# A change to a kernel

A Trainium2 kernel in Tile for eight cores. Each change is traced through the code before it is run; then its result is given, and at the end why.

## The inputs

From the reference program:

~~~python
kernel_name = 'mk_seq_postln_d1_jaxref_r8_a663a2'
~~~

The reference program's inputs, by name, type and shape, before any split over the cores:

~~~text
L0_attn_x: bfloat16 [1, 2048, 256]
L0_attn_Wq: bfloat16 [256, 256]
L0_attn_Wkv_down: bfloat16 [256, 64]
L0_attn_Wk_up: bfloat16 [64, 256]
L0_attn_Wv_up: bfloat16 [64, 256]
L0_ffn_gate_w: bfloat16 [16, 256]
L0_ffn_w1: bfloat16 [16, 176, 256]
L0_ffn_w2: bfloat16 [16, 256, 176]
L0_ffn_w3: bfloat16 [16, 176, 256]
L0_ffn_sw1: bfloat16 [352, 256]
L0_ffn_sw2: bfloat16 [256, 352]
L0_ffn_sw3: bfloat16 [352, 256]
~~~

## The kernel

This version passes the check below.

~~~python
import numpy as np
import ml_dtypes
import concourse.bass as bass
import concourse.tile as tile
from concourse import mybir
BF = mybir.dt.bfloat16
F32 = mybir.dt.float32
FR = mybir.dt.float32r
U32 = mybir.dt.uint32
ACT = mybir.ActivationFunctionType
ALU = mybir.AluOpType
ALL = [list(range(8))]
AXES = ("core_a", "core_b", "hbm")
SHIFT = 80.0
def input_shard_spec():
    return {
        "L0_attn_Wq": (None, AXES),
        "L0_attn_Wk_up": (None, AXES),
        "L0_attn_Wv_up": (None, AXES),
        "L0_ffn_w1": (AXES, None, None),
        "L0_ffn_w2": (AXES, None, None),
        "L0_ffn_w3": (AXES, None, None),
        "L0_ffn_sw1": (AXES, None),
        "L0_ffn_sw2": (None, AXES),
        "L0_ffn_sw3": (AXES, None),
    }
def _rope_table():
    freqs = 1.0 / 10000.0 ** (np.arange(0, 12, 2, dtype=np.float32) / 12)
    emb = np.arange(2048, dtype=np.float32)[:, None] * freqs[None, :].astype(np.float32)
    c, s = np.cos(emb), np.sin(emb)
    t = np.zeros((2048, 32), np.float32)
    t[:, :4] = 1.0
    t[:, 4:16:2] = c
    t[:, 5:16:2] = c
    t[:, 18:24] = -s
    t[:, 26:32] = s
    return np.ascontiguousarray(t.reshape(16, 128, 32).transpose(1, 0, 2))
def _selectors():
    e = np.zeros((3, 8, 128), np.int64)
    for r in range(8):
        e[0, r], e[1, r] = r, 8 + r
        e[2, r, 0:48], e[2, r, 48:96], e[2, r, 96:128] = r, 8 + r, 16
    e = e.reshape(-1)
    return (e[None, :] == np.arange(17)[:, None]).astype(ml_dtypes.bfloat16)
def kernel(tc, ins, outs):
    nc = tc.nc
    x = ins["L0_attn_x"]
    out = outs[0].rearrange("b s d -> (b s) d")
    xf = x.rearrange("b s d -> (b s) d")
    rope_d = nc.inline_tensor(_rope_table(), name="ropetab")
    sel_d = nc.inline_tensor(_selectors(), name="seltab")
    g_dram = [nc.dram_tensor(f"g_dram{i}", [16, n], BF) for i, n in enumerate((128, 64))]
    with (
        tc.sbuf_pool(name="const", bufs=1) as cp,
        tc.sbuf_pool(name="work", bufs=2) as wp,
        tc.sbuf_pool(name="pbuf", bufs=8) as ppool,
        tc.psum_pool(name="ps_s", bufs=3) as ps_s,
        tc.psum_pool(name="ps_o", bufs=2) as ps_o,
        tc.psum_pool(name="ps_m", bufs=2) as ps_m,
        tc.psum_pool(name="ps_y", bufs=1) as ps_y,
        tc.manual_schedule(engines={mybir.EngineType.PE, mybir.EngineType.Activation, mybir.EngineType.SP, mybir.EngineType.Pool, mybir.EngineType.DVE}),
    ):
        xT = cp.tile([128, 2, 2048], BF, name="xT")
        wd = cp.tile([128, 2, 64], BF, name="wd")
        nc.sync.dma_start(out=wd[:], in_=ins["L0_attn_Wkv_down"].rearrange("(h p) l -> p h l", p=128))
        wu = cp.tile([64, 64], BF, name="wu")
        nc.sync.dma_start(out=wu[:, 0:32], in_=ins["L0_attn_Wk_up"][:, :])
        nc.sync.dma_start(out=wu[:, 32:64], in_=ins["L0_attn_Wv_up"][:, :])
        wall = cp.tile([128, 2, 96], BF, name="wall")
        wlo = cp.tile([128, 2, 64], BF, name="wlo")
        nc.sync.dma_start_transpose(out=xT[:, :, 0:512], in_=xf[0:512, :])
        nc.scalar.dma_start(out=wall[:, :, 0:32], in_=ins["L0_attn_Wq"].rearrange("(h p) c -> p h c", p=128))
        rope = cp.tile([128, 16, 32], F32, name="rope")
        nc.sync.dma_start(out=rope[:, 0:4, :], in_=rope_d[:, 0:4, :])
        nc.sync.dma_start_transpose(out=xT[:, :, 512:1024], in_=xf[512:1024, :])
        nc.sync.dma_start(out=rope[:, 4:16, :], in_=rope_d[:, 4:16, :])
        for j in (2, 3):
            nc.sync.dma_start_transpose(out=xT[:, :, 512 * j:512 * j + 512], in_=xf[512 * j:512 * j + 512, :])
        nat = {}
        for nm, snm in (("w1", "sw1"), ("w3", "sw3")):
            t = cp.tile([128, 3, 256], BF, name=nm + "n")
            tl = cp.tile([12, 256], BF, name=nm + "l")
            w = ins["L0_ffn_" + nm]
            sh = ins["L0_ffn_" + snm]
            nc.sync.dma_start(out=t[:, 0:2, :], in_=w[:, 0:128, :].rearrange("e p d -> p e d"))
            nc.sync.dma_start(out=t[0:48, 2, :], in_=w[0, 128:176, :])
            nc.sync.dma_start(out=t[48:96, 2, :], in_=w[1, 128:176, :])
            nc.sync.dma_start(out=t[96:128, 2, :], in_=sh[0:32, :])
            nc.sync.dma_start(out=tl[:], in_=sh[32:44, :])
            nat[nm] = (t, tl)
        w2n = cp.tile([128, 2, 396], BF, name="w2n")
        for h in range(2):
            src = ins["L0_ffn_w2"][:, 128 * h:128 * h + 128, :].rearrange("e p i -> p e i")
            nc.sync.dma_start(out=w2n[:, h, 0:256].rearrange("p (e i) -> p e i", e=2), in_=src[:, :, 0:128])
            nc.sync.dma_start(out=w2n[:, h, 256:352].rearrange("p (e i) -> p e i", e=2), in_=src[:, :, 128:176])
        nc.sync.dma_start(out=w2n[:, :, 352:396], in_=ins["L0_ffn_sw2"].rearrange("(h p) i -> p h i", p=128))
        gw = cp.tile([16, 256], BF, name="gw")
        nc.sync.dma_start(out=gw[:], in_=ins["L0_ffn_gate_w"][:, :])
        pid = nc.sync.partition_id()
        xo = [cp.tile([n, 256], BF, name=f"xo{i}") for i, n in enumerate((128, 64, 64))]
        for t, (t0, n) in zip(xo, ((0, 128), (1024, 64), (1536, 64))):
            v = xf[t0:t0 + 8 * n, :].rearrange("(r p) d -> r p d", r=8)
            nc.sync.dma_start(out=t[:], in_=v[bass.ds(pid, 1)].rearrange("o p d -> (o p) d"))
        sel = cp.tile([17, 3072], BF, name="sel")
        nc.sync.dma_start(out=sel[:], in_=sel_d[:, :])
        idb = cp.tile([128, 128], BF, name="idb")
        idf = cp.tile([128, 128], F32, name="idf")
        nc.gpsimd.memset(idb[:], 1.0)
        nc.gpsimd.affine_select(idb[:], idb[:], pattern=[[-1, 128]], compare_op=ALU.is_equal, fill=0.0, base=0, channel_multiplier=1)
        qk = cp.tile([128, 16, 4, 64], BF, name="qk")
        nc.gpsimd.memset(qk[:, :, :, 48:64], 0.0)
        nc.gpsimd.memset(qk[:, :, 0:2, 48:49], -SHIFT)
        nc.gpsimd.memset(qk[:, :, 2:4, 48:50], 1.0)
        va = cp.tile([128, 16, 98], FR, name="va")
        vz = cp.tile([128, 49], F32, name="vz")
        nc.gpsimd.memset(vz[:], 0.0)
        nc.gpsimd.memset(vz[:, 16:17], 1.0)
        for h in range(2):
            nc.gpsimd.tensor_copy(va[:, :, 49 * h + 16:49 * h + 49], vz[:, 16:49].unsqueeze(1).broadcast_to([128, 16, 33]))
        nc.gpsimd.tensor_copy(idf[:], idb[:])
        iota = cp.tile([128, 16], F32, name="iota")
        nc.gpsimd.iota(iota[:], pattern=[[1, 16]], base=0, channel_multiplier=0, allow_small_or_imprecise_dtypes=True)
        mhalf = cp.tile([128, 1], F32, name="mhalf")
        nc.gpsimd.memset(mhalf[:], -0.5)
        gt = cp.tile([17, 64], BF, name="gt")
        gb = [cp.tile([128, 3, 8, n], BF, name=f"gb{i}") for i, n in enumerate((128, 64))]
        for i in range(2):
            nc.gpsimd.memset(gb[i][96:128, 2], 0.5)
        def fold_weights():
            pd = ps_m.tile([64, 256], BF, name="pd", tag="m")
            for h in range(2):
                nc.tensor.transpose(pd[:, 128 * h:128 * h + 128], wd[:, h, :], idb[:])
            wdT = cp.tile([64, 256], BF, name="wdT")
            nc.vector.tensor_copy(wdT[:], pd[:])
            pf = ps_m.tile([128, 2, 64], F32, name="pf", tag="m")
            for h in range(2):
                nc.tensor.matmul(pf[:, h, :], wdT[:, 128 * h:128 * h + 128], wu[:], start=True, stop=True)
            nc.vector.tensor_copy(wall[:, :, 32:96], pf[:])
            nc.vector.tensor_tensor(wlo[:], pf[:], wall[:, :, 32:96], ALU.subtract)
        pending = []
        def flush():
            todo = pending[:]
            pending.clear()
            for fn in todo:
                fn()
        qT = cp.tile([128, 2048], BF, name="qT")
        kT = cp.tile([128, 2048], BF, name="kT")
        def qkv(j):
            js = slice(4 * j, 4 * j + 4)
            pq = ps_m.tile([128, 4, 96], F32, name="pq", tag="m")
            for i in range(4):
                for h in range(2):
                    xt = xT[:, h, 512 * j + 128 * i:512 * j + 128 * i + 128]
                    nc.tensor.matmul(pq[:, i, :], xt, wall[:, h, :], start=h == 0, stop=False)
                    nc.tensor.matmul(pq[:, i, 32:96], xt, wlo[:, h, :], start=False, stop=h == 1)
            nc.scalar.copy(va[:, js, :].rearrange("p t (h c) -> p t h c", h=2)[:, :, :, 0:16], pq[:, :, 64:96].rearrange("p t (h c) -> p t h c", h=2))
            pending.append(lambda: rotate(j, pq))
        def rotate(j, pq):
            js = slice(4 * j, 4 * j + 4)
            src = pq[:, :, 0:64].rearrange("p t (h c) -> p t h c", h=4)
            a = wp.tile([128, 4, 4, 16], F32, name="ra")
            b = wp.tile([128, 4, 4, 16], F32, name="rb")
            tab = rope[:, js, :].unsqueeze(2)
            nc.vector.tensor_tensor(a[:], src, tab[:, :, :, 0:16].broadcast_to([128, 4, 4, 16]), ALU.mult)
            nc.vector.tensor_tensor(b[:, :, :, 0::2], src[:, :, :, 1::2], tab[:, :, :, 16:24].broadcast_to([128, 4, 4, 8]), ALU.mult)
            nc.vector.tensor_tensor(b[:, :, :, 1::2], src[:, :, :, 0::2], tab[:, :, :, 24:32].broadcast_to([128, 4, 4, 8]), ALU.mult)
            nc.vector.tensor_tensor(a[:], a[:], b[:], ALU.add)
            nc.vector.tensor_copy(qk[:, js, :, 0:16], a[:])
            nc.vector.tensor_tensor(qk[:, js, 0:2, 16:32], a[:, :, 0:2, :], qk[:, js, 0:2, 0:16], ALU.subtract)
            nc.vector.tensor_tensor(qk[:, js, 2:4, 32:48], a[:, :, 2:4, :], qk[:, js, 2:4, 0:16], ALU.subtract)
            dup = nc.scalar.copy if j == 0 else nc.vector.tensor_copy
            dup(qk[:, js, 0:2, 32:48], qk[:, js, 0:2, 0:16])
            dup(qk[:, js, 2:4, 16:32], qk[:, js, 2:4, 0:16])
        def qk_turn(j):
            pr = ps_m.tile([128, 2, 512], BF, name="pr", tag="m")
            for s in (1, 0):
                for i in range(4):
                    nc.tensor.transpose(pr[:, s, 128 * i:128 * i + 128], qk[:, 4 * j + i, 2 * s:2 * s + 2].rearrange("p h c -> p (h c)"), idb[:])
            def evac():
                nc.vector.tensor_copy(kT[:, 512 * j:512 * j + 512], pr[:, 1, :])
                (nc.scalar.copy if j == 0 else nc.vector.tensor_copy)(qT[:, 512 * j:512 * j + 512], pr[:, 0, :])
            pending.append(evac)
        o_send = [cp.tile([n, 8, 34], F32, name=f"o_send{i}") for i, n in enumerate((128, 64, 64))]
        o_recv = [cp.tile([n, 8, 34], F32, name=f"o_recv{i}") for i, n in enumerate((128, 64, 64))]
        class Block:
            def __init__(self, j):
                self.j = j
                self.groups = [[(4 * j + 1, 0, 384, 128), (4 * j + 3, 384, 128, 384)], [(4 * j + 2, 0, 256, 256)]]
                self.groups += [[(kb, 0, 512, 0)] for kb in range(4 * j, -1, -1)]
                self.count = [0, 0]
                self.total = 2 * (4 * j + 4)
                self.po = None
            def scores(self, g):
                j = self.j
                width = sum(s[2] for s in g)
                s_ps = [ps_s.tile([128, 512], F32, name="s_ps", tag="s") for _ in range(2)]
                for kb, off, w, qo in g:
                    for h in range(2):
                        nc.tensor.matmul(
                            s_ps[h][:, off:off + w],
                            kT[64 * h:64 * h + 50, 128 * kb:128 * kb + 128],
                            qT[64 * h:64 * h + 50, 512 * j + qo:512 * j + 512],
                            start=True, stop=True, tile_position=(64 * h, 0),
                        )
                ps = []
                for h in range(2):
                    p_sb = ppool.tile([128, 512], FR, name="p_sb", tag="p")
                    nc.scalar.activation(p_sb[:, 0:width], s_ps[h][:, 0:width], ACT.Exp, scale=0.25)
                    for kb, off, w, qo in g:
                        if kb >= 4 * j:
                            seg = p_sb[:, off:off + 128]
                            nc.gpsimd.affine_select(seg, seg, pattern=[[1, 128]], compare_op=ALU.is_ge, fill=0.0, base=0, channel_multiplier=-1)
                    ps.append(p_sb)
                return ps
            def values(self, g, ps):
                if self.po is None:
                    self.po = [ps_o.tile([49, 512], F32, name="po", tag="o") for _ in range(2)]
                for kb, off, w, qo in g:
                    for h in range(2):
                        for z in range(2):
                            nc.tensor.matmul(
                                self.po[z][:, qo:512],
                                va[64 * z:64 * z + 64, kb, 17 * h:17 * h + 49],
                                ps[h][64 * z:64 * z + 64, off:off + w],
                                start=self.count[z] == 0, stop=self.count[z] == self.total - 1,
                                tile_position=(64 * z, 0), skip_group_check=True,
                            )
                            self.count[z] += 1
            def evacuate(self):
                self.oa = wp.tile([49, 512], F32, name="oa")
                ob = wp.tile([49, 512], F32, name="ob")
                nc.scalar.copy(self.oa[:], self.po[0][:])
                nc.vector.tensor_copy(ob[:], self.po[1][:])
                self.ob = ob
                if self.j < 3:
                    pending.append(lambda: nc.vector.tensor_tensor(self.oa[:], self.oa[:], ob[:], ALU.add))
            def turn(self):
                j = self.j
                n = 128 if j < 2 else 64
                m = 512 // n
                ot = ps_m.tile([n, m, 64], F32, name="ot", tag="m")
                for i in range(m):
                    if j < 3:
                        nc.tensor.transpose(ot[:, i, 0:49], self.oa[:, n * i:n * i + n], idf[0:49, 0:49])
                    else:
                        for k, t in enumerate((self.oa, self.ob)):
                            nc.tensor.matmul(ot[:, i, 0:49], t[:, n * i:n * i + n], idf[0:49, 0:49], start=k == 0, stop=k == 1)
                dst = o_send[max(j - 1, 0)][:, (4 * j if j < 2 else 0):(4 * j + 4 if j < 2 else 8), :].rearrange("p s (h c) -> p s h c", h=2)
                src = ot[:].rearrange("p s (h c) -> p s h c", h=2)[:, :, :, 0:17]
                pending.append(lambda: nc.vector.tensor_copy(dst, src))
        def exchange(i):
            with tc.collective(replica_groups=ALL, shared_outs=[o_recv[i][:]], sems=1) as cc:
                (recv,) = cc.sems
                inc = cc.remote_dma_broadcast_einops(o_recv[i][:], o_send[i][:], remote_sem=recv, rearrange="R p S f -> S p R f")
                cc.wait_inc(recv, inc, acquire=[o_recv[i][:]])
        s13 = cp.tile([128, 2, 2, 396], BF, name="s13")
        s2 = cp.tile([128, 3, 256], BF, name="s2")
        s2l = cp.tile([12, 256], BF, name="s2l")
        w13 = cp.tile([128, 8, 2, 2, 396], BF, name="w13")
        w2T = cp.tile([128, 8, 3, 256], BF, name="w2T")
        w2L = cp.tile([96, 256], BF, name="w2L")
        gT = cp.tile([128, 2, 16], BF, name="gT")
        w13L = cp.tile([128, 2, 2, 8, 12], BF, name="w13L")
        def turn_w13(k):
            t, tl = nat[("w1", "w3")[k]]
            pw = ps_m.tile([128, 2, 512], BF, name="pw", tag="m")
            for h in range(2):
                for c in range(3):
                    nc.tensor.transpose(pw[:, h, 128 * c:128 * c + 128], t[:, c, 128 * h:128 * h + 128], idb[:])
                nc.tensor.transpose(pw[:, h, 384:396], tl[:, 128 * h:128 * h + 128], idb[0:12, 0:12])
            pending.append(lambda: nc.vector.tensor_copy(s13[:, k], pw[:, :, 0:396]))
        def turn_w2():
            pw = ps_m.tile([128, 4, 256], BF, name="pw2", tag="m")
            for h in range(2):
                for c in range(3):
                    nc.tensor.transpose(pw[:, c, 128 * h:128 * h + 128], w2n[:, h, 128 * c:128 * c + 128], idb[:])
                nc.tensor.transpose(pw[0:12, 3, 128 * h:128 * h + 128], w2n[:, h, 384:396], idb[:])
            pending.append(lambda: nc.vector.tensor_copy(s2[:], pw[:, 0:3, :]))
            pending.append(lambda: nc.vector.tensor_copy(s2l[:], pw[0:12, 3, :]))
        def gather_w2():
            pg = ps_m.tile([128, 2, 16], BF, name="pg", tag="m")
            for h in range(2):
                nc.tensor.transpose(pg[:, h, :], gw[:, 128 * h:128 * h + 128], idb[0:16, 0:16])
            nc.vector.tensor_copy(gT[:], pg[:])
            with tc.collective(replica_groups=ALL, shared_outs=[w2T[:], w2L[:]], sems=1) as cc:
                (recv,) = cc.sems
                inc = cc.remote_dma_broadcast_einops(w2T[:].rearrange("p r c d -> p r (c d)"), s2[:].rearrange("p c d -> p (c d)"), remote_sem=recv, repeat="R p f -> S p R f")
                inc += cc.remote_dma_broadcast_einops(w2L[:], s2l[:], remote_sem=recv, repeat="R p f -> S (R p) f")
                cc.wait_inc(recv, inc, acquire=[w2T[:], w2L[:]])
        def gather_w13():
            with tc.collective(replica_groups=ALL, shared_outs=[w13[:]], sems=1) as cc:
                (recv,) = cc.sems
                inc = cc.remote_dma_broadcast_einops(w13[:].rearrange("p r a h c -> p r (a h c)"), s13[:].rearrange("p a h c -> p (a h c)"), remote_sem=recv, repeat="R p f -> S p R f")
                cc.wait_inc(recv, inc, acquire=[w13[:]])
        def leftover_w13():
            nc.gpsimd.tensor_copy(w13L[:], w13[:, :, :, :, 384:396].rearrange("p r k h c -> p k h r c"))
        def layernorm(dst, src, n, later=False):
            st = wp.tile([128, 6], F32, name="st")
            nc.vector.bn_stats(st[0:n], src)
            mv = wp.tile([128, 2], F32, name="mv")
            nc.vector.bn_aggr(mv[0:n], st[0:n])
            ve = wp.tile([128, 1], F32, name="ve")
            nc.vector.tensor_scalar(ve[0:n], mv[0:n, 1:2], 1e-5, None, ALU.add)
            rs = wp.tile([128, 1], F32, name="rs")
            nc.gpsimd.tensor_tensor(rs[0:n], ve[0:n], mhalf[0:n], ALU.pow)
            fin = lambda: nc.vector.tensor_scalar(dst, src, mv[0:n, 0:1], rs[0:n], ALU.subtract, ALU.mult)
            pending.append(fin) if later else fin()
        def w13c(k, c, h):
            return w13[:, c % 8, k, h, 128 * (c // 8):128 * (c // 8) + 128] if c < 24 else w13L[:, k, h].rearrange("p r c -> p (r c)")
        class Piece:
            def __init__(self, i):
                self.i, self.n = i, (128, 64, 64)[i]
                n = self.n
                self.base = (0, 1024, 1536)[i]
                self.x1 = cp.tile([n, 256], F32, name=f"x1_{i}")
                self.xh = cp.tile([128, 2, n], BF, name=f"xh_{i}")
                self.hT = cp.tile([128, 25, n], BF, name=f"hT_{i}")
                self.fs = cp.tile([n, 256], BF, name=f"fs_{i}")
                self.fr = cp.tile([n, 8, 256], BF, name=f"fr_{i}")
                self.y = None
            def norm(self):
                n, i = self.n, self.i
                o = o_recv[i][:].rearrange("p r (h c) -> p r h c", h=2)
                rl = wp.tile([n, 8, 2, 1], F32, name=f"rl{i}", bufs=1)
                nc.vector.reciprocal(rl[:], o[:, :, :, 16:17])
                xr = wp.tile([n, 256], F32, name=f"xr{i}", bufs=1)
                nc.vector.tensor_tensor(xr[:].rearrange("p (r h c) -> p r h c", r=8, h=2), o[:, :, :, 0:16], rl[:].broadcast_to([n, 8, 2, 16]), ALU.mult)
                nc.vector.tensor_tensor(xr[:], xr[:], xo[i][:], ALU.add)
                layernorm(self.x1[:], xr[:], n, True)
            def turn(self):
                n = self.n
                px = ps_m.tile([128, 2, 128], F32, name="px", tag="m")
                for h in range(2):
                    nc.tensor.transpose(px[:, h, 0:n], self.x1[:, 128 * h:128 * h + 128], idf[0:n, 0:n])
                self.xl = wp.tile([128, 2, n], BF, name=f"xl{self.i}", bufs=1)
                def evac():
                    nc.vector.tensor_copy(self.xh[:], px[:, :, 0:n])
                    nc.vector.tensor_tensor(self.xl[:], px[:, :, 0:n], self.xh[:], ALU.subtract)
                pending.append(evac)
            def gate(self):
                n, i = self.n, self.i
                pl = ps_m.tile([n, 16], F32, name="pl", tag="m")
                k = 0
                for t in (self.xh, self.xl):
                    for h in range(2):
                        nc.tensor.matmul(pl[:], t[:, h, :], gT[:, h, :], start=k == 0, stop=k == 3)
                        k += 1
                pending.append(lambda: self.pick(pl))
            def pick(self, pl):
                n, i = self.n, self.i
                lg = wp.tile([n, 16], F32, name=f"lg{i}", bufs=1)
                nc.vector.tensor_copy(lg[:], pl[:])
                m8 = wp.tile([n, 8], F32, name=f"m8{i}", bufs=1)
                i8 = wp.tile([n, 8], U32, name=f"i8{i}", bufs=1)
                nc.vector.max(m8[:], lg[:])
                nm = wp.tile([n, 1], F32, name=f"nm{i}", bufs=1)
                nc.vector.tensor_scalar(nm[:], m8[:, 0:1], -1.0, None, ALU.mult)
                nc.vector.max_index(i8[:], m8[:], lg[:])
                self.eg = wp.tile([n, 16], F32, name=f"eg{i}", bufs=1)
                self.se = wp.tile([n, 1], F32, name=f"se{i}", bufs=1)
                fi = wp.tile([n, 2], F32, name=f"fi{i}", bufs=1)
                nc.vector.tensor_copy(fi[:], i8[:, 0:2])
                self.mk = wp.tile([n, 16], F32, name=f"mk{i}", bufs=1)
                nc.vector.tensor_scalar(self.mk[:], iota[0:n], fi[:, 0:1], None, ALU.is_equal)
                nc.vector.scalar_tensor_tensor(self.mk[:], iota[0:n], fi[:, 1:2], self.mk[:], ALU.is_equal, ALU.add)
                self.lg, self.nm = lg, nm
            def gate_exp(self):
                n, i = self.n, self.i
                nc.scalar.activation(self.eg[:], self.lg[:], ACT.Exp, bias=self.nm[:], accum_out=self.se[:])
                pending.append(self.gates)
            def gates(self):
                n, i = self.n, self.i
                re = wp.tile([n, 1], F32, name=f"re{i}", bufs=1)
                nc.vector.reciprocal(re[:], self.se[:])
                nc.vector.tensor_scalar(self.mk[:], self.mk[:], re[:], 0.5, ALU.mult, ALU.mult)
                self.g = wp.tile([n, 17], BF, name=f"g{i}", bufs=1)
                nc.vector.memset(self.g[:, 16:17], 0.5)
                nc.vector.tensor_tensor(self.g[:, 0:16].rearrange("p (w r) -> p r w", w=2), self.eg[:].rearrange("p (r w) -> p r w", w=2), self.mk[:].rearrange("p (r w) -> p r w", w=2), ALU.mult)
            def gate_turn(self):
                n, i = self.n, self.i
                pgt = ps_m.tile([17, n], BF, name="pgt", tag="m")
                nc.tensor.transpose(pgt[:], self.g[:], idb[0:n, 0:n])
                pending.append(lambda: nc.vector.tensor_copy(gt[:], pgt[:]) if i == 2 else self.spread(pgt))
            def spread(self, pgt):
                n, i = self.n, self.i
                gs = wp.tile([16, n], BF, name=f"gs{i}", bufs=1)
                nc.vector.tensor_copy(gs[:], pgt[0:16, :])
                nc.sync.dma_start(out=g_dram[i][:, :], in_=gs[:])
                gd = g_dram[i][:, :].rearrange("(w r) t -> w r t", w=2)
                nc.sync.dma_start(out=gb[i][:, 0:2], in_=gd.unsqueeze(0).broadcast_to([128, 2, 8, n]))
                for w in range(2):
                    nc.sync.dma_start(out=gb[i][48 * w:48 * w + 48, 2], in_=gd[w].unsqueeze(0).broadcast_to([48, 8, n]))
            def spread_pe(self, z):
                n = self.n
                pg = ps_m.tile([128, 8, n], F32, name="pgb", tag="m")
                for c in range(8):
                    nc.tensor.matmul(pg[:, c, :], sel[:, 128 * (8 * z + c):128 * (8 * z + c) + 128], gt[:], start=True, stop=True)
                hT = self.hT[:, 8 * z:8 * z + 8, :]
                pending.append(lambda: nc.vector.tensor_tensor(hT, hT, pg[:], ALU.mult))
            def up(self, cs, tail):
                n, i = self.n, self.i
                per = (512 if tail else 256) // n
                m = 96 if cs[0] == 24 else 128
                nn = len(cs)
                if tail:
                    u1 = ps_s.tile([128, per, n], F32, name="u1", tag="s")[0:m, 0:nn]
                    u3 = ps_o.tile([128, per, n], F32, name="u3", tag="o")[0:m, 0:nn]
                else:
                    u = ps_m.tile([128, 2, per, n], F32, name="u", tag="m")
                    u1, u3 = u[0:m, 0, 0:nn], u[0:m, 1, 0:nn]
                for k, u in ((0, u1), (1, u3)):
                    for c in cs:
                        for h in range(2):
                            nc.tensor.matmul(u[:, c - cs[0], :], w13c(k, c, h), self.xh[:, h, :], start=h == 0, stop=h == 1)
                hT = self.hT[0:m, cs[0]:cs[0] + nn, :]
                th = wp.tile([128, per, n], BF, name=f"th{tail}{i}", bufs=2)[0:m, 0:nn]
                nc.scalar.activation(th, u1, ACT.Tanh, scale=0.5)
                if tail:
                    t3 = wp.tile([128, per, n], BF, name=f"t3{i}", bufs=2)[0:m, 0:nn]
                    nc.scalar.copy(t3, u3)
                    u3 = t3
                uu = wp.tile([128, per, n], BF, name=f"uu{tail}{i}", bufs=2)[0:m, 0:nn]
                def combine():
                    nc.vector.scalar_tensor_tensor(uu, th, 1.0, u1, ALU.add, ALU.mult)
                    if m == 96:
                        nc.vector.scalar_tensor_tensor(hT, uu, 0.5, u3, ALU.mult, ALU.mult)
                    else:
                        nc.vector.tensor_tensor(hT, uu, u3, ALU.mult)
                pending.append(combine)
            def weigh(self, z):
                sl = slice(8 * z, 8 * z + 8)
                g = gb[self.i][:, z]
                hT = self.hT[:, sl, :]
                (nc.gpsimd if self.i == 0 else nc.vector).tensor_tensor(hT, hT, g, ALU.mult)
            def down(self, z):
                n, i = self.n, self.i
                last_c = 23
                self.first = self.y is None
                if self.y is None:
                    shape = [128, 256] if n == 128 else [128, 2, n]
                    self.y = ps_y.tile(shape, F32, name="y", tag="y")
                for c in (range(8 * z, 8 * z + 8) if z < 3 else [24]):
                    hT = self.hT[:, c, :] if c < 24 else self.hT[0:96, c, :]
                    self.first = self.first and c == 24
                    w2 = w2T[:, c % 8, c // 8, :] if c < 24 else w2L[:]
                    if n == 128:
                        nc.tensor.matmul(self.y[:], hT, w2, start=self.first, stop=c == last_c)
                    else:
                        for h in range(2):
                            nc.tensor.matmul(self.y[:, h, :], w2[:, 128 * h:128 * h + 128], hT, start=self.first and h == 0, stop=c == last_c and h == 1, skip_group_check=True)
            def close(self):
                n, i = self.n, self.i
                y = self.y
                if n == 64:
                    ys = wp.tile([128, 2, n], F32, name=f"ys{i}", bufs=1)
                    nc.scalar.copy(ys[:], y[:])
                    y = ps_m.tile([n, 256], F32, name="yt", tag="m")
                    for h in range(2):
                        nc.tensor.transpose(y[:, 128 * h:128 * h + 128], ys[:, h, :], idf[:])
                x2 = wp.tile([n, 256], F32, name=f"x2{i}", bufs=1)
                nc.vector.tensor_tensor(x2[:], self.x1[:], y[:], ALU.add)
                layernorm(self.fs[:], x2[:], n)
            def publish(self):
                n, i = self.n, self.i
                with tc.collective(replica_groups=ALL, shared_outs=[self.fr[:]], sems=1) as cc:
                    (recv,) = cc.sems
                    inc = cc.remote_dma_broadcast_einops(self.fr[:], self.fs[:], remote_sem=recv, repeat="R p f -> S p R f")
                    cc.wait_inc(recv, inc, acquire=[self.fr[:]])
                nc.sync.dma_start(out=out[self.base:self.base + 8 * n, :].rearrange("(r p) d -> p r d", r=8), in_=self.fr[:])
        P = [Piece(i) for i in range(3)]
        blocks = [Block(j) for j in range(4)]
        steps = [(bl, g) for bl in blocks for g in bl.groups]
        last = {}
        for n, (bl, g) in enumerate(steps):
            last[bl.j] = n
        chain, bulk = [], []
        def add(step, fn, *a):
            chain.append((step, fn, a))
        def add_chain(p, step, gap):
            add(step, p.turn)
            add(step + 1, p.gate)
            add(step + 1 + gap, p.gate_exp)
            add(step + 2 + 2 * gap, p.gate_turn)
        def hand_over(i):
            blocks[i + 1].turn()
            exchange(i)
            P[i].norm()
        add(0, turn_w13, 0)
        add(0, qk_turn, 1)
        add(1, turn_w13, 1)
        add(2, turn_w2)
        add(3, qkv, 2)
        add(3, gather_w13)
        add(3, blocks[0].turn)
        add(6, qk_turn, 2)
        add(8, qkv, 3)
        add(last[1] + 2, blocks[1].turn)
        add(last[1] + 2, exchange, 0)
        add(last[1] + 2, qk_turn, 3)
        add(last[1] + 3, gather_w2)
        add(last[1] + 5, P[0].norm)
        add(last[1] + 9, P[0].turn)
        add(last[1] + 10, P[0].gate)
        add(last[1] + 12, P[0].gate_exp)
        add(last[1] + 13, leftover_w13)
        add(last[1] + 14, P[0].gate_turn)
        add(last[2] + 2, blocks[2].turn)
        add(last[2] + 2, exchange, 1)
        add(last[2] + 6, P[1].norm)
        add(last[2] + 9, P[1].turn)
        add(last[2] + 10, P[1].gate)
        add(last[2] + 12, P[1].gate_exp)
        add(last[2] + 14, P[1].gate_turn)
        early = 6
        for b in range(early):
            bulk.append((last[1] + 11, P[0].up, ([2 * b, 2 * b + 1], False)))
        def pop(step, k):
            for _ in range(k):
                flush()
                for q in (chain, bulk)[0:2 if step % 2 == 0 else 1]:
                    if q and q[0][0] <= step:
                        _, fn, a = q.pop(0)
                        fn(*a)
                        break
        def do(fn, *a):
            flush()
            fn(*a)
        fold_weights()
        do(qkv, 0)
        do(qkv, 1)
        rot1 = pending.pop()
        do(qk_turn, 0)
        flush()
        pending.append(rot1)
        LOOK = 2
        ready = {}
        for n in range(LOOK):
            ready[n] = steps[n][0].scores(steps[n][1])
        for n, (bl, g) in enumerate(steps):
            if n + LOOK < len(steps):
                pop(n, 1)
                ready[n + LOOK] = steps[n + LOOK][0].scores(steps[n + LOOK][1])
            pop(n, 1 if n < 3 else 0)
            bl.values(g, ready.pop(n))
            if n == last[bl.j]:
                bl.evacuate()
        flush()
        print("LEFT", len(chain), len(bulk))
        while chain or bulk:
            pop(10 ** 6, 1)
        o, q, p = P
        rest = list(range(2 * early, 24))
        ups = [rest[k:k + 4] for k in range(0, len(rest), 4)]
        do(o.up, ups[0], True)
        do(blocks[3].turn)
        do(exchange, 2)
        for cs in ups[1:]:
            do(o.up, cs, True)
        do(o.up, [24], True)
        for z in range(3):
            do(o.weigh, z)
        do(q.up, list(range(0, 8)), True)
        do(p.norm)
        do(q.up, list(range(8, 16)), True)
        do(o.down, 3)
        do(o.down, 0)
        do(q.up, list(range(16, 24)), True)
        do(p.turn)
        do(o.down, 1)
        do(p.gate)
        do(q.up, [24], True)
        do(p.up, list(range(0, 8)), True)
        do(p.gate_exp)
        do(o.down, 2)
        do(o.close)
        do(p.up, list(range(8, 16)), True)
        do(p.gate_turn)
        for z in range(3):
            do(q.weigh, z)
        do(p.up, list(range(16, 24)), True)
        do(q.down, 3)
        for z in range(3):
            do(q.down, z)
        do(p.up, [24], True)
        do(p.spread_pe, 0)
        do(q.close)
        do(p.spread_pe, 1)
        do(p.spread_pe, 2)
        do(p.down, 3)
        for z in range(3):
            do(p.down, z)
        do(o.publish)
        do(q.publish)
        do(p.close)
        p.publish()
~~~

## The check

Each version is built for the chip and then run in the instruction-level simulator with its race detector on. The run must end, and the outputs must be finite and agree with the reference within bounds. A version can fail by a data race, a semaphore race, a deadlock, NaN or inf, wrong values, a read of memory that it has not written, or a refusal by the build. The simulator fills memory that was never written with NaN and refuses most reads of bytes that still belong to an earlier tile. Tile gives a tile its slot at its first write; tiles of one tag take their slots in the order in which the code first writes them, while other ready work may be reordered; a deadlock over slots is found when the kernel is built.

## Change 1, to the kernel above

~~~diff
--- before.py
+++ after.py
@@ -64,8 +64,8 @@
         wd = cp.tile([128, 2, 64], BF, name="wd")
         nc.sync.dma_start(out=wd[:], in_=ins["L0_attn_Wkv_down"].rearrange("(h p) l -> p h l", p=128))
         wu = cp.tile([64, 64], BF, name="wu")
-        nc.sync.dma_start(out=wu[:, 0:32], in_=ins["L0_attn_Wk_up"][:, :])
-        nc.sync.dma_start(out=wu[:, 32:64], in_=ins["L0_attn_Wv_up"][:, :])
+        nc.scalar.dma_start(out=wu[:, 0:32], in_=ins["L0_attn_Wk_up"][:, :])
+        nc.scalar.dma_start(out=wu[:, 32:64], in_=ins["L0_attn_Wv_up"][:, :])
         wall = cp.tile([128, 2, 96], BF, name="wall")
         wlo = cp.tile([128, 2, 64], BF, name="wlo")
         nc.sync.dma_start_transpose(out=xT[:, :, 0:512], in_=xf[0:512, :])
@@ -126,15 +126,24 @@
         gb = [cp.tile([128, 3, 8, n], BF, name=f"gb{i}") for i, n in enumerate((128, 64))]
         for i in range(2):
             nc.gpsimd.memset(gb[i][96:128, 2], 0.5)
+        wz = cp.tile([128, 512], BF, name="wz")
+        nc.vector.memset(wz[:], 0.0)
+        def warm(count, cols=512):
+            wps = ps_y.tile([128, 512], F32, name="wps", tag="y")
+            for _ in range(count):
+                nc.tensor.matmul(wps[:, 0:cols], wz[:, 0:128], wz[:, 0:cols], start=True, stop=True)
         def fold_weights():
+            warm(5)
             pd = ps_m.tile([64, 256], BF, name="pd", tag="m")
             for h in range(2):
                 nc.tensor.transpose(pd[:, 128 * h:128 * h + 128], wd[:, h, :], idb[:])
+            warm(3)
             wdT = cp.tile([64, 256], BF, name="wdT")
             nc.vector.tensor_copy(wdT[:], pd[:])
             pf = ps_m.tile([128, 2, 64], F32, name="pf", tag="m")
             for h in range(2):
                 nc.tensor.matmul(pf[:, h, :], wdT[:, 128 * h:128 * h + 128], wu[:], start=True, stop=True)
+            warm(2)
             nc.vector.tensor_copy(wall[:, :, 32:96], pf[:])
             nc.vector.tensor_tensor(wlo[:], pf[:], wall[:, :, 32:96], ALU.subtract)
         pending = []
@@ -206,10 +215,9 @@
                 for h in range(2):
                     p_sb = ppool.tile([128, 512], FR, name="p_sb", tag="p")
                     nc.scalar.activation(p_sb[:, 0:width], s_ps[h][:, 0:width], ACT.Exp, scale=0.25)
-                    for kb, off, w, qo in g:
-                        if kb >= 4 * j:
-                            seg = p_sb[:, off:off + 128]
-                            nc.gpsimd.affine_select(seg, seg, pattern=[[1, 128]], compare_op=ALU.is_ge, fill=0.0, base=0, channel_multiplier=-1)
+                    if g[0][0] >= 4 * j:
+                        seg = p_sb[:].rearrange("p (s c) -> p s c", c=128)[:, 0:4:3, :] if len(g) == 2 else p_sb[:, 0:128].unsqueeze(1)
+                        nc.gpsimd.affine_select(seg, seg, pattern=[[0, len(g)], [1, 128]], compare_op=ALU.is_ge, fill=0.0, base=0, channel_multiplier=-1)
                     ps.append(p_sb)
                 return ps
             def values(self, g, ps):
@@ -486,7 +494,7 @@
             exchange(i)
             P[i].norm()
         add(0, turn_w13, 0)
-        add(0, qk_turn, 1)
+        add(1, qk_turn, 1)
         add(1, turn_w13, 1)
         add(2, turn_w2)
         add(3, qkv, 2)
@@ -529,18 +537,23 @@
         do(qkv, 0)
         do(qkv, 1)
         rot1 = pending.pop()
+        warm(5, 256)
         do(qk_turn, 0)
+        warm(4, 256)
         flush()
         pending.append(rot1)
-        LOOK = 2
+        LOOK = 3
         ready = {}
         for n in range(LOOK):
             ready[n] = steps[n][0].scores(steps[n][1])
         for n, (bl, g) in enumerate(steps):
-            if n + LOOK < len(steps):
-                pop(n, 1)
-                ready[n + LOOK] = steps[n + LOOK][0].scores(steps[n + LOOK][1])
-            pop(n, 1 if n < 3 else 0)
+            pop(n, 1)
+            while len(ready) + n < len(steps) and len(ready) <= (2 if steps[n + len(ready)][0].j == 1 else LOOK):
+                m = n + len(ready)
+                if steps[m][1] is steps[m][0].groups[0]:
+                    flush()
+                ready[m] = steps[m][0].scores(steps[m][1])
+            flush() if n == 1 else pop(n, 1 if n < 4 else 0)
             bl.values(g, ready.pop(n))
             if n == last[bl.j]:
                 bl.evacuate()
~~~

### Trace

1. Hunks in order.
(a) The two `wu` loads move from the SP queue to the ACT queue.
(b) New `wz` [128,512] BF in SBUF, with a VectorE memset, and `warm`, which writes a `wps` tile in `ps_y` tag "y" (one slot). Three calls sit in `fold_weights`.
(c) The mask over `p_sb` becomes one `affine_select` per tile, with a two-level pattern.
(d) `qk_turn(1)` moves in the chain from step 0 to step 1.
(e) Two more warm calls surround `qk_turn(0)`. `LOOK` becomes 3, with a `while` that bounds `len(ready)`. The pops change, touching tags "s" (3), "p" (8), "m" (2) and the `pending` order.

2. Loads of `wu`. Both are plain same-dtype copies, so ACT may issue them; the Trainium skill's DMA page allows plain DMAs on SP or ACT. The reader is `nc.tensor.matmul(pf[:, h, :], ..., wu[:], ...)`, traced after both writes on the same tile, so Tile's semaphores cover it. The transposes all stay on `nc.sync`, so no second transposing stream appears.

3. Warm operands. `nc.vector.memset(wz[:], 0.0)` covers all 512 columns and is traced before any call. The matmul takes 128 stationary columns, 512 BF moving columns and F32 out: 512 x 4 = 2048 bytes, exactly one bank. PSUM slots total 3+2+2+1 = 8 banks, as before, since a PSUM tile pads to a bank. With `cols=256` only half is written and nobody reads it.

4. Can the warm tiles hold slot "y" for ever, or damage `y`? Each `warm` call makes a new tile whose only accessors are PE matmuls traced inside that call. The next `wps`, and later `Piece.y`, are first written by PE afterwards, so every release lies behind in program order. The bank's has_written bits are left set by the warm matmuls. In `down(3)` the first matmul has c = 24 and `self.first` true, hence `start=True`. For n = 128 it writes M = 128 partitions, clearing the bank in all four quadrants. For n = 64 the h = 0 matmul, also M = 128, clears the whole bank and h = 1 overwrites its own columns. Zeros and bits from warming cannot survive into a sum.

5. Space: `wz` adds 1024 bytes per partition. A rough sum of const (about 140 KB), pbuf (16 KB) and work (about 43 KB) gives about 200,000 bytes against about 212,992. It fits with some 12 KB left.

6. Does the merged mask hit the same columns? `groups[0]` is `(4j+1, 0, 384, 128), (4j+3, 384, 128, 384)`. The view [128,4,128] sliced `0:4:3` selects s = 0 and 3, offsets 0 and 384, matching both `off` values. Width is 384+128 = 512, so all bytes were written by Exp. Pattern `[[0, 2], [1, 128]]` gives the value c - p for both segments, the old condition. `groups[1]` has kb = 4j+2 and the third group kb = 4j, both >= 4j, with segment 0:128 as [128,1,128]. Groups below 4j are skipped as before. GpSimd touches SBUF only, and partitions still come from dim 0. Is a slice whose length is not a multiple of its step accepted? `src[:, :, :, 1::2]` already slices 15 remaining elements by 2. The zero step is a pattern coefficient, not an address step. The Trainium skill does not say more of it.

7. Steps per block: 3, 7, 11, 15, so 36 in all, with `last` = 2, 9, 20, 35. Before the loop, `pending` after `qkv(1)` holds rotate(1), which is taken out. `qk_turn(0)` then adds evac0, `flush()` emits it, and rotate(1) is put back. Scores 0, 1 and 2 use kT/qT columns 0:512, written by evac0. All three belong to block 0.

8. First trips.
n=0: pop flushes rotate(1) and runs `turn_w13(0)`. ready = 3 and step 3 has j = 1, where the limit is 2, so no scores. The second pop flushes the s13 copy; the chain head is now at step 1. values(0).
n=1: pop runs `qk_turn(1)`, after rotate(1). ready = {1,2}; step 3 is its block's `groups[0]`, so `flush()` emits evac1 before the scores. The moved entry is therefore still in time.
n=2: `turn_w13(1)`, score 4, then a flush and `turn_w2`; values(2); evacuate.
n=3: `qkv(2)`, score 5, then rotate(2) and `gather_w13`, whose s13 copies are both already traced.
n=4: `blocks[0].turn`; its `oa` add was flushed at n=3.

9. Block starts. `qk_turn(2)` runs at n=6 and evac2 is flushed at n=7. There ready = {7,8}; step 9 is scored, then step 10 (j = 2, len 3 <= 3), after evac2. `qkv(3)` is at n=8 and rotate(3) at n=9. Chain pops then give `blocks[1].turn` n=11, exchange n=12, `qk_turn(3)` n=13, evac3 at n=14. Step 21, first of block 3, is scored at n=18. Every read of qT/kT follows its writer.

10. Does deeper lookahead overrun tag "p"? At n=18, after the while, ready = {18,...,21}: 4 x 2 = 8 tiles, exactly `bufs=8`. Scoring step n+3 reuses the slots of step n-1, whose values matmuls are earlier in PE order. For its slot the Exp waits on those matmuls, which are traced earlier, so no cycle. Tag "s" has three slots; each Exp follows its score matmuls within the same `scores` call, and step m+1 waits only on earlier Exps. Tag "o": `evacuate` for block j is traced before block j+1's first values call.

11. Tag "m" order: pd, pf, pq0, pq1, pr0, pw(0), pr1, pw(1), pw2, pq2. pr0 needs pq0 released, and rotate(0) was traced by `do(qkv, 1)`. pw(0) comes after rotate(1) and evac0. pr1 and later tiles each follow a flush of the previous tile's reader. No writer waits on a reader placed after it on an in-order engine.

12. Last trips. At n=33 ready = {33,34,35} and 3+33 = 36 fails the guard before `steps[...]` is indexed. The pop now also runs at n = 34, which emits P[1].gate_turn; its `gates` was flushed at n=33. n=35 finds nothing for the chain. Any remaining bulk is drained by the `while chain or bulk` loop. P[0].up at n=20 follows the xh evacuation flushed at n=18 and `gather_w13` at n=3. `oa` slots (2) are reused at n=20 and n=35, after their turns at n=4 and n=11.

13. Collectives: all cores share one order, so no cross-core cycle is added. Receive buffers are each used once.

14. Weighing: no fault was found. The riskiest access is the eighth live `p_sb`, closed by `bl.values(g, ready.pop(n))` preceding the next scoring. Next is the block 1 read of qT, closed by `flush()` under `steps[m][0].groups[0]`. Remaining doubt lies with builder checks on unread PSUM tiles or the zero-step pattern. The forecast is a pass.

Verdict before the run: it passes the check (chance of passing: 88 in 100).

### Result

The version passed the check.

## Why change 1 passed

A near version read memory that it had not written, or went out of bounds:

~~~text
concourse.bass_interp.WorkerFailure: Worker process crashed during simulation: 1 (exit code 1), 2 (exit code 1), 3 (exit code 1), 4 (exit code 1), 5 (exit code 1), 6 (exit code 1), 7 (exit code 1), 8 (exit code 1)
Worker 1 raised RuntimeError: Attempt to read data for sbuf tensor kT_192 (id: 34) accessed memory that's uninitialized
(The other workers' errors are in this exception's `raised`, and on stderr.)
~~~

From that version to this one:

~~~diff
--- before.py
+++ after.py
@@ -495,5 +495,5 @@
             P[i].norm()
         add(0, turn_w13, 0)
-        add(0, qk_turn, 1)
+        add(1, qk_turn, 1)
         add(1, turn_w13, 1)
         add(2, turn_w2)
@@ -548,8 +548,11 @@
             ready[n] = steps[n][0].scores(steps[n][1])
         for n, (bl, g) in enumerate(steps):
-            if n + LOOK < len(steps):
-                pop(n, 1)
-                ready[n + LOOK] = steps[n + LOOK][0].scores(steps[n + LOOK][1])
-            pop(n, 1 if n < 3 else 0)
+            pop(n, 1)
+            while len(ready) + n < len(steps) and len(ready) <= (2 if steps[n + len(ready)][0].j == 1 else LOOK):
+                m = n + len(ready)
+                if steps[m][1] is steps[m][0].groups[0]:
+                    flush()
+                ready[m] = steps[m][0].scores(steps[m][1])
+            flush() if n == 1 else pop(n, 1 if n < 4 else 0)
             bl.values(g, ready.pop(n))
             if n == last[bl.j]:
~~~

The easiest break is block 1's first scores. `steps[3]` is block 1's `groups[0]`, with `kb` 5 and 7, so its matmuls read `kT` from column 640 and from column 896. Only `evac` of `qk_turn(1)` writes columns 512:1024, and it runs when `pending` is flushed.

The near version scored `steps[n + LOOK]` straight after one `pop`. With `LOOK = 3` and n=0, that pop flushed `rot1` and ran `turn_w13(0)`. Then `steps[3]` was scored with neither the transposes nor `evac` issued. The message, uninitialized `kT_192`, fits this read, though it does not name the instruction.

Here the limit `2 if steps[n + len(ready)][0].j == 1` stops the loop at n=0, where three steps are ready. At n=1 `pop` runs `qk_turn(1)`. Two steps are ready, and `if steps[m][1] is steps[m][0].groups[0]: flush()` emits `evac` before the matmuls. Blocks 2 and 3 are in order too: their copies are flushed at n=7 and n=14, and their first scores come at n=7 and n=18. Block 2 has no trip to spare: the `pop` at n=7 flushes its copy just before the scores of that same trip.

The rule comes from the code and the message: Tile tracks only writes already traced, so a read issued earlier finds no writer to wait for. The passing kernel was protected by `LOOK = 2`, which scored `steps[3]` at n=1.

On a chip. No chip run of this version is shown, and a pass in the simulator leaves that open.

The trace in hindsight. Step 8 decided it: it ran n=0 and n=1 by hand and found the limit of 2 and the `flush()` that put `evac1` before the block 1 scores, the very order the near version lacked. Step 9 does the same for the later blocks; recounting gives its n=7, n=14 and n=18. Step 10's eight live `p_sb` tiles recount as 4 x 2, first reached at n=7. Step 14 ranked that slot reuse above the `qT`/`kT` order, which the near run shows to be the real edge. The result settles the doubts in steps 6 and 14: the `0:4:3` view, the zero-step pattern and the unread `wps` tiles were accepted.

To carry over. When a software-pipelined loop's lookahead is deepened, find the first trip that scores the next block and check that the deferred copy feeding it has already been issued, not merely queued in `pending`.
